# Expert loop re-pipelined one stage deeper, a third shared-expert unit moved ahead of it, and turn counts loaded earlier

A Trainium2 kernel in raw Bass, reviewed for correctness before it was run.

## The reference

~~~python
import numpy as np
import jax
import jax.numpy as jnp
def _softmax(x, axis=-1):
    return jax.nn.softmax(x, axis=axis)
def _gelu(x):
    return jax.nn.gelu(x, approximate=True)
def _silu(x):
    return jax.nn.silu(x)
def _sigmoid(x):
    return jax.nn.sigmoid(x)
def _layernorm(x, axis=-1, eps=1e-05):
    m = jnp.mean(x, axis=axis, keepdims=True)
    v = jnp.var(x, axis=axis, keepdims=True)
    return (x - m) / jnp.sqrt(v + eps)
def _scatter_add(tgt, idx, src, axis=0):
    return tgt.at[idx].add(src)
def _segment_sum(src, seg, n):
    return jax.ops.segment_sum(src, seg, n)
kernel_name = 'mk_xattn_ffn_d1_seqx_r8_1d90e1'
def setup_inputs(seed: int=0):
    np.random.seed(seed)
    _w = jnp.asarray
    def _rec_inputs():
        import jax
        import jax.numpy as jnp
        _rk = jax.random.key(seed)
        x = 0.5 + 0.2887 * jax.random.normal(jax.random.fold_in(_rk, 1), (4, 256, 256), jnp.float32)
        _lenS = 256 - jax.random.randint(jax.random.fold_in(_rk, 7), (4,), 0, max(1, 256 // 4) + 1, jnp.int32)
        _lenS2 = 256 - jax.random.randint(jax.random.fold_in(_rk, 8), (4,), 0, max(1, 256 // 4) + 1, jnp.int32)
        _ctx_512P = jax.random.normal(jax.random.fold_in(_rk, 11), (4, 16, 64), jnp.float32)
        _ctx_512c = jax.random.dirichlet(jax.random.fold_in(_rk, 511), 0.3 * jnp.ones((16,), jnp.float32), (4, 256))
        _ctx_512t = jnp.einsum('bsk,bkd->bsd', _ctx_512c, _ctx_512P)
        _ctx_512t = _ctx_512t * jax.lax.rsqrt(jnp.mean(jnp.square(_ctx_512t)) + 1e-12) * 0.953939
        ctx_512 = 7.22013e-05 + 1.00017 * (_ctx_512t + 0.3 * jax.random.normal(jax.random.fold_in(_rk, 611), (4, 256, 64), jnp.float32))
        _validS = jnp.arange(256)[None, :] < _lenS[:, None]
        _validS2 = jnp.arange(256)[None, :] < _lenS2[:, None]
        _causal = jnp.tril(jnp.ones((256, 256), dtype=bool))
        mask_SxS2_bk1 = jnp.broadcast_to(_validS2[0:1, :], (256, 256))
        mask_BxS2_bf0 = jnp.logical_not(jnp.ones((4, 256), dtype=bool))
        return (x, ctx_512, mask_SxS2_bk1, mask_BxS2_bf0)
    x, ctx_512, mask_SxS2_bk1, mask_BxS2_bf0 = _rec_inputs()
    def _L0_xattn_setup():
        import jax, jax.numpy as jnp
        import numpy as np
        B, S, H = (8, 256, 64)
        key = jax.random.key(seed)
        kq, kk, kqc, kwq, kwk = jax.random.split(key, 5)
        q = jax.random.normal(kq, (B, S, H), dtype=jnp.float32)
        k = jax.random.normal(kk, (B, S, H), dtype=jnp.float32)
        qc_score = jax.random.uniform(kqc, (B, S, S), dtype=jnp.float32)
        attn_mask = jnp.triu(jnp.ones((S, S), dtype=bool), k=1)
        key_padding_mask = jnp.zeros((B, S), dtype=bool)
        scale = 1.0 / np.sqrt(H)
        Wq = jax.random.normal(kwq, (H, H), dtype=jnp.float32) * scale
        Wk = jax.random.normal(kwk, (H, H), dtype=jnp.float32) * scale
        bq = jnp.zeros((H,), dtype=jnp.float32)
        bk = jnp.zeros((H,), dtype=jnp.float32)
        return {'q': q, 'k': k, 'attn_mask': attn_mask, 'key_padding_mask': key_padding_mask, 'qc_score': qc_score, 'Wq': Wq, 'bq': bq, 'Wk': Wk, 'bk': bk}
    _L0_xattn_all = _L0_xattn_setup()
    _L0_xattn_in = {k: v for k, v in _L0_xattn_all.items() if k in ('Wq', 'bq', 'Wk', 'bk')}
    del _L0_xattn_all
    def _L0_ffn_setup():
        import jax, jax.numpy as jnp
        import numpy as np
        B, T, D, E, F, K, ND = (2, 32, 256, 64, 64, 4, 4)
        H = F * K
        N_SHARED = 2
        key = jax.random.key(seed)
        ks = jax.random.split(key, 12)
        s = lambda k, shape: jax.random.normal(k, shape, jnp.float32) * 0.02
        x = jax.random.normal(ks[0], (B, T, D), jnp.float32)
        Wr = s(ks[1], (E, D))
        router_bias = jnp.zeros((E,), jnp.float32)
        affinity = s(ks[2], (E, ND))
        te_W1 = s(ks[3], (D // 2, D))
        te_b1 = jnp.zeros((D // 2,), jnp.float32)
        te_W2 = s(ks[4], (ND, D // 2))
        te_b2 = jnp.zeros((ND,), jnp.float32)
        Wg = s(ks[5], (E, D, F))
        Wu = s(ks[6], (E, D, F))
        Wd = s(ks[7], (E, F, D))
        Sg = s(ks[8], (N_SHARED, D, H))
        Su = s(ks[9], (N_SHARED, D, H))
        Sd = s(ks[10], (N_SHARED, H, D))
        return dict(x=x, Wr=Wr, router_bias=router_bias, affinity=affinity, te_W1=te_W1, te_b1=te_b1, te_W2=te_W2, te_b2=te_b2, Wg=Wg, Wu=Wu, Wd=Wd, Sg=Sg, Su=Su, Sd=Sd)
    _L0_ffn_all = _L0_ffn_setup()
    _L0_ffn_in = {k: v for k, v in _L0_ffn_all.items() if k in ('Wr', 'router_bias', 'affinity', 'te_W1', 'te_b1', 'te_W2', 'te_b2', 'Wg', 'Wu', 'Wd', 'Sg', 'Su', 'Sd')}
    del _L0_ffn_all
    return {'x': x, 'ctx_512': ctx_512, 'mask_SxS2_bk1': mask_SxS2_bk1, 'mask_BxS2_bf0': mask_BxS2_bf0, 'L0_xattn_Wq': _L0_xattn_in['Wq'], 'L0_xattn_bq': _L0_xattn_in['bq'], 'L0_xattn_Wk': _L0_xattn_in['Wk'], 'L0_xattn_bk': _L0_xattn_in['bk'], 'L0_ffn_Wr': _L0_ffn_in['Wr'], 'L0_ffn_router_bias': _L0_ffn_in['router_bias'], 'L0_ffn_affinity': _L0_ffn_in['affinity'], 'L0_ffn_te_W1': _L0_ffn_in['te_W1'], 'L0_ffn_te_b1': _L0_ffn_in['te_b1'], 'L0_ffn_te_W2': _L0_ffn_in['te_W2'], 'L0_ffn_te_b2': _L0_ffn_in['te_b2'], 'L0_ffn_Wg': _L0_ffn_in['Wg'], 'L0_ffn_Wu': _L0_ffn_in['Wu'], 'L0_ffn_Wd': _L0_ffn_in['Wd'], 'L0_ffn_Sg': _L0_ffn_in['Sg'], 'L0_ffn_Su': _L0_ffn_in['Su'], 'L0_ffn_Sd': _L0_ffn_in['Sd']}
def reference(x, ctx_512, mask_SxS2_bk1, mask_BxS2_bf0, L0_xattn_Wq, L0_xattn_bq, L0_xattn_Wk, L0_xattn_bk, L0_ffn_Wr, L0_ffn_router_bias, L0_ffn_affinity, L0_ffn_te_W1, L0_ffn_te_b1, L0_ffn_te_W2, L0_ffn_te_b2, L0_ffn_Wg, L0_ffn_Wu, L0_ffn_Wd, L0_ffn_Sg, L0_ffn_Su, L0_ffn_Sd):
    import jax
    import jax.numpy as jnp
    def _L0_xattn_ref(q, k, attn_mask, key_padding_mask, qc_score, Wq, bq, Wk, bk):
        import jax, jax.numpy as jnp
        import numpy as np
        B, S, H = (8, 256, 64)
        qp = jnp.einsum('bsh,oh->bso', q, Wq) + bq
        kp = jnp.einsum('bth,oh->bto', k, Wk) + bk
        scaling = jnp.asarray(float(H) ** (-0.5), dtype=qp.dtype)
        scores = jnp.einsum('bsh,bth->bst', qp, kp) * scaling
        scores = scores * qc_score
        mask = attn_mask[None, :, :] | key_padding_mask[:, None, :]
        scores = jnp.where(mask, -jnp.inf, scores)
        return jax.nn.softmax(scores, axis=-1)
    def _L0_ffn_ref(x, Wr, router_bias, affinity, te_W1, te_b1, te_W2, te_b2, Wg, Wu, Wd, Sg, Su, Sd):
        import jax, jax.numpy as jnp
        import numpy as np
        B, T, D, E, F, K, ND = (2, 32, 256, 64, 64, 4, 4)
        H = F * K
        N_SHARED = 2
        b, t, d = x.shape
        n = b * t
        flat = x.reshape(n, d)
        xm = x.mean(axis=1)
        h1 = jax.nn.gelu(xm @ te_W1.T + te_b1, approximate=False)
        task_dist = jax.nn.softmax(h1 @ te_W2.T + te_b2, axis=-1)
        dom = task_dist @ affinity.T
        logits = (flat @ Wr.T).reshape(b, t, E) + 0.5 * dom[:, None, :]
        logits = logits.reshape(n, E)
        scores = jax.nn.softmax(logits, axis=-1)
        _, topk_idx = jax.lax.top_k(logits + router_bias, K)
        topk_scores = jnp.take_along_axis(scores, topk_idx, axis=-1)
        topk_scores = topk_scores / (topk_scores.sum(-1, keepdims=True) + 1e-08)
        combine = jnp.zeros((n, E), x.dtype).at[jnp.arange(n)[:, None], topk_idx].add(topk_scores)
        g = jnp.einsum('nd,edf->enf', flat, Wg)
        u = jnp.einsum('nd,edf->enf', flat, Wu)
        h = jax.nn.silu(g) * u
        hw = h * combine.T[:, :, None]
        out = jnp.einsum('enf,efd->nd', hw, Wd)
        for i in range(Sg.shape[0]):
            sh = jax.nn.silu(flat @ Sg[i]) * (flat @ Su[i])
            out = out + sh @ Sd[i]
        return out.reshape(b, t, d)
    x = x + _L0_xattn_ref(ctx_512, ctx_512, mask_SxS2_bk1, mask_BxS2_bf0, _layernorm(x, axis=-1), L0_xattn_Wq, L0_xattn_bq, L0_xattn_Wk, L0_xattn_bk)
    x = x + _L0_ffn_ref(_layernorm(x, axis=-1), L0_ffn_Wr, L0_ffn_router_bias, L0_ffn_affinity, L0_ffn_te_W1, L0_ffn_te_b1, L0_ffn_te_W2, L0_ffn_te_b2, L0_ffn_Wg, L0_ffn_Wu, L0_ffn_Wd, L0_ffn_Sg, L0_ffn_Su, L0_ffn_Sd)
    return x
_drawn_inputs = setup_inputs
def setup_inputs(seed=0):
    import zlib
    import numpy as np
    out = dict(_drawn_inputs(seed))
    spreads = {'L0_xattn_bq': (0.0, 0.8),
     'L0_xattn_bk': (0.0, 0.8),
     'L0_ffn_router_bias': (0.0, 0.8),
     'L0_ffn_te_b1': (0.0, 2.0),
     'L0_ffn_te_b2': (0.0, 2.0)}
    factors = {'L0_ffn_Wr': 7.691,
     'L0_ffn_affinity': 8.0,
     'L0_ffn_te_W1': 182.265,
     'L0_ffn_te_W2': 8.0,
     'L0_ffn_Wg': 7.189,
     'L0_ffn_Wu': 7.097,
     'L0_ffn_Wd': 7.109,
     'L0_ffn_Sg': 6.796,
     'L0_ffn_Su': 6.7,
     'L0_ffn_Sd': 6.72}
    for name, (base, spread) in spreads.items():
        noise = np.random.default_rng([zlib.crc32(name.encode()), seed]).standard_normal(out[name].shape)
        drawn = base * np.exp(spread * noise) if base else spread * noise
        out[name] = jnp.asarray(drawn.astype(out[name].dtype))
    for name, factor in factors.items():
        out[name] = (out[name] * factor).astype(out[name].dtype)
    return out
~~~

## The kernel before

This version passed the check below.

Parts that the change does not touch are left out, as marked.

~~~python
from contextlib import ExitStack
import concourse.bass as bass
from concourse import mybir
F32 = mybir.dt.float32
F16 = mybir.dt.float16
BF16 = mybir.dt.bfloat16
I32 = mybir.dt.int32
U32 = mybir.dt.uint32
U8 = mybir.dt.uint8
ALU = mybir.AluOpType
ACT = mybir.ActivationFunctionType
AX = mybir.AxisListType
P = 128
B, S, D = 4, 256, 256
H = 64
E, F, K, ND = 64, 64, 4, 4
NSH, HSH = 2, 256
N = B * S
NT = N // P
TPB = S // P
DC = D // P
HB = P // 2
NP = E // 2
OT = 16
MAXOV = 32
NG = 2 * MAXOV
ND2 = (NP + OT) // 2
SLOTS = (NP + MAXOV) * P
STEP = N
NJ = NT * K
GJ = 2 * K
BIG = 1e30
SENTINEL = -3e38
CHOSEN = 3e38
ROUND = 12582912.0
SKIP = 5001.0
EPS = 1e-5
XD = 3
XB = 2 * XD
YD = 3
GROUP_W = DC * 2 * F + D // 2
G0, G1 = 0, DC * 2 * F
LG_BANK = (4, 6)
NC = 8
EARLY = 2
NR = NJ // GJ
def build_xattn_moe(nc, x, proj, amask, kmask, router, task, b2, rbias, shared, w, out):
    z_dram = nc.dram_tensor("z_rows", (N, D), F32, kind="Internal").ap()
    y_dram = nc.dram_tensor("y_slots", (SLOTS, D), I32, kind="Internal").ap()
    with ExitStack() as ctx:
        def sb(name, shape, dt=F32):
            return ctx.enter_context(nc.sbuf_tensor(name, shape, dt))
        def sem(name):
            return ctx.enter_context(nc.semaphore(name))
        w_sb = sb("w_sb", [P, E, GROUP_W])
        wgu_v = w_sb[:, :, G0:G1].rearrange("p e (c n) -> p e c n", c=DC)
        shared_sb = sb("shared_sb", [P, NSH * 2 * DC * HSH + NSH * DC * D])
        sgu_sb = shared_sb[:, 0:NSH * 2 * DC * HSH].rearrange("p (i g c h) -> p i g c h", i=NSH, g=2, c=DC)
        sd_sb = shared_sb[:, NSH * 2 * DC * HSH:].rearrange("p (q d) -> p q d", d=D)
        proj_sb = sb("proj_sb", [P, N + 2 * H + 2])
# ... lines 61 to 76 left out
        qkT = sb("qkT", [P, 2, N])
        sgu_v = qkT[:, :, :].rearrange("p a (r n) -> p a r n", r=2)
        sc = sb("sc", [P, 2, TPB, S])
        kneg = z[:, 0:B, :].rearrange("p b t -> p (b t)")
        aneg = z[:, B:B + TPB, :]
        xg = sb("xg", [P, XB, D])
        xgT = sb("xgT", [P, 2, 2, DC, P])
        sg = sb("sg", [P, 2, 2, F])
        hh = sb("hh", [P, 2, 2, 2, F])
        hT = sb("hT", [P, 2, 2, P])
        ysb = sb("ysb", [P, YD, 2, D])
        tok_now = sb("tok_now", [P, 2], U32)
        ident = sb("ident", [P, P])
# ... lines 90 to 147 left out
        banks = ctx.enter_context(nc.psum_tensor("pb", [P, 8, 512], F32))
# ... lines 149 to 176 left out
        xT_ps, xT_sb, tok_set, gu_ps, silu_ok, h_ok, hT_ps, hT_sb, y_ps, y_sb = (
            sem("xT_ps"), sem("xT_sb"), sem("tok_set"), sem("gu_ps"), sem("silu_ok"), sem("h_ok"), sem("hT_ps"),
            sem("hT_sb"), sem("y_ps"), sem("y_sb"))
        zeroed = sem("zeroed")
        y_out = [sem(f"y_out{n}") for n in range(YD)]
        back = [sem(f"back{n}") for n in range(NC)]
        pick_ok, w_step = sem("pick_ok"), sem("w_step")
        down_ps, mixed, shared_in, out_ok = sem("down_ps"), sem("mixed"), sem("shared_in"), sem("out_ok")
        def x_rows(dram, b):
            return dram[b * S:(b + 1) * S, :].rearrange("(c p) d -> p c d", p=P)
        def turn_count(eng):
            eng.wait_ge(turns_step, 3)
            return eng.value_load(turns[0:1, 0:1], min_val=1, max_val=(MAXOV - OT) // 2)
        units = [(0, 0, 0), (0, 0, 1), (0, 1, 0), (1, 0, 0), (1, 1, 0), (0, 1, 1), (1, 0, 1), (1, 1, 1)]
        block = ctx.enter_context(nc.Block())
        @block.sync
        def _(sp):
            sp.dma_start(proj_sb[0:H, :], proj).then_inc(ld_proj, 16)
            sp.dma_start(xs[:, 0:TPB, :], x_rows(x, 0)).then_inc(ld_x[0], 16)
            sp.dma_start(kmask_sb[:, :], kmask.partition_broadcast(P)).then_inc(ld_kmask, 16)
            sp.dma_start(amask_sb[:, :, :], amask.rearrange("(c p) t -> p c t", p=P)).then_inc(ld_mask, 16)
            for b in range(1, B):
                sp.dma_start(xs[:, TPB * b:TPB * (b + 1), :], x_rows(x, b)).then_inc(ld_x[b], 16)
            sp.dma_start(router_sb[:, :], router).then_inc(ld_router, 16)
            sp.dma_start(aff_sb[:, :], task).then_inc(ld_task, 16)
            sp.dma_start(b2_sb[:, :], b2.partition_broadcast(B)).then_inc(ld_b2, 16)
            sp.dma_start(rb_sb[:, :], rbias.partition_broadcast(P)).then_inc(ld_rb, 16)
            sp.dma_start(shared_sb[:, :], shared).then_inc(ld_shared, 16)
            def load_weights(n):
                sp.dma_start(w_sb[:, 8 * n:8 * (n + 1), :], w[8 * n:8 * (n + 1), :, :].rearrange("e p n -> p e n")).then_inc(ld_w[n], 16)
            for n in range(4):
                load_weights(n)
            for b in range(B):
                sp.wait_ge(z_ok, TPB * (b + 1))
                sp.dma_start(x_rows(z_dram, b), z[:, TPB * b:TPB * (b + 1), :]).then_inc(z_out, 16)
                load_weights(4 + b)
            def store(at, ring):
                return sp.dma_start(y_dram[at, :].rearrange("(i p) d -> p i d", p=P), ysb[:, ring, :, :].bitcast(I32))
            def experts_of(place):
                _, vals = nc.values_load_multi_w_load_instructions(
                    group_e[0:1, place], engines=[mybir.EngineType.SP], min_val=0, max_val=E - 1,
                    skip_runtime_bounds_check_because="VectorE has bounded the expert of every group by E - 1")
                return list(vals)
            def reload(entry, expert):
                return sp.dma_start(w_sb[:, entry, :], w[bass.ds(expert, 1), :, :].rearrange("o p n -> p (o n)"))
            for d in range(ND2):
                sp.wait_ge(y_sb, d + 1)
                store(slice(2 * d * P, 2 * (d + 1) * P), d % YD).then_inc(y_out[d % YD], 16)
                if d == 0:
                    sp.wait_ge(at_ok, 2)
                if d < OT + 2 and d % 2 == 0:
                    pair = experts_of(slice(2 * d, 2 * d + 4))
                if d < OT + 2:
                    for h in range(2):
                        reload(2 * d + h, pair[2 * (d % 2) + h]).then_inc(ld_over[d // 2], 16)
            n_turns = turn_count(sp)
            with sp.Fori(0, n_turns) as turn:
                sp.wait_ge(y_sb, turn + (ND2 + 1))
                store(bass.ds(turn * (2 * P) + 2 * ND2 * P, 2 * P), ND2 % YD).then_inc(y_out[ND2 % YD], 16)
                later = experts_of(bass.ds(turn * 4 + (2 * OT + 4), 4))
                for h in range(4):
                    reload(2 * OT + h, later[h]).then_inc(ld_over[OT // 2], 16)
            sp.wait_ge(mixed, K)
            sp.wait_ge(ld_over[OT // 2], n_turns * 64 + 64)
            for i in range(NT):
                sp.wait_ge(mixed, (i + 1) * K)
                sp.wait_ge(shared_in, i + 1)
                sp.dma_start(out[i * P:(i + 1) * P, :], xs[:, i, :]).then_inc(out_ok, 16)
            sp.wait_ge(out_ok, 16 * NT)
        @block.gpsimd
        def _(pool):
# ... lines 248 to 254 left out
            g.iota(e_step[:, :], [[STEP, E]], base=0, channel_multiplier=0, allow_small_or_imprecise_dtypes=True).then_inc(step_ok, 1)
            pool.wait_ge(const_ok, 3)
            g.affine_select(out=ident[:, :], in_=ident[:, :], compare_op=ALU.not_equal, fill=1.0, base=0,
                            pattern=[[-1, P]], channel_multiplier=1).then_inc(const_ok, 1)
            g.affine_select(out=tri[:, :], in_=ones_bf[:, :], compare_op=ALU.is_ge, fill=0.0, base=0,
                            pattern=[[1, P]], channel_multiplier=-1).then_inc(const_ok, 1)
            g.memset(tri_less[:, :], float(HB)).then_inc(const_ok, 1)
            pool.wait_ge(const_ok, 8)
            g.affine_select(out=tri_less[:, :], in_=tri_less[:, :], compare_op=ALU.is_gt, fill=0.0, base=0,
                            pattern=[[1, E]], channel_multiplier=-1).then_inc(const_ok, 1)
            def add_masks(b):
                if b == 0:
                    pool.wait_ge(aneg_ok, 1)
                    pool.wait_ge(mask_ok, 1)
                g.tensor_tensor(mb[:, :, b, :], aneg, kneg[:, b * S:(b + 1) * S].unsqueeze(1).broadcast_to([P, TPB, S]),
                                ALU.add).then_inc(mask_ok, 1)
            for b in range(B):
                t = slice(TPB * b, TPB * (b + 1))
                pool.wait_ge(var1, b + 1)
                g.tensor_tensor(rstd1[:, t], veps[:, 0, t], mhalf[:, t], ALU.pow).then_inc(rstd1_ok, 1)
                if b >= 1:
# ... lines 276 to 279 left out
            for b in range(B):
                pool.wait_ge(var2, b + 1)
                t = slice(TPB * b, TPB * (b + 1))
                g.tensor_tensor(rstd2[:, t], veps[:, 1, t], mhalf[:, t], ALU.pow).then_inc(rstd2_ok, 1)
            pool.wait_ge(lmax_ok, 1)
            g.tensor_tensor(logit[:, :, :], logit[:, :, :], lmax[:, :].unsqueeze(2).broadcast_to([P, NT, E]),
                            ALU.subtract).then_inc(lsub_ok, 1)
            pool.wait_ge(z_out, 16 * B)
            pool.wait_ge(zeroed, 1)
            pool.wait_ge(tok_step, 3)
            for t in range(2 * ND2):
                n = t % XB
                if t >= XB:
                    pool.wait_ge(xT_ps, t // 2 - XD + 1)
                if t == NP:
                    pool.wait_ge(tok_step, 5)
                which = tok[:, t:t + 1] if t < NP else tok_over[:, t - NP:t - NP + 1]
                g.indirect_dma_start(xg[:, n, :], None, z_dram, bass.IndirectOffsetOnAxis(ap=which, axis=0),
                                     bounds_check=N - 1, oob_is_err=False).then_inc(got[n], 16)
            pool.wait_ge(xT_ps, ND2 - XD + 1)
            turn_no = ctx.enter_context(pool.register("turn_no"))
            pool.reg_mov(turn_no, 1)
            n_turns = turn_count(pool)
            with pool.Fori(0, n_turns) as _:
                pool.wait_ge(tok_set, turn_no)
                pool.reg_add(turn_no, turn_no, 1)
                for i in range(2):
                    n = 2 * (ND2 % XD) + i
                    g.indirect_dma_start(xg[:, n, :], None, z_dram, bass.IndirectOffsetOnAxis(ap=tok_now[:, i:i + 1], axis=0),
                                         bounds_check=N - 1, oob_is_err=False).then_inc(got[n], 16)
            for n in range(YD):
                more = n_turns * 16 if n == ND2 % YD else 0
                pool.wait_ge(y_out[n], more + 16 * ((ND2 - 1 - n) // YD + 1))
            last_row = n_turns * (2 * P) + (2 * ND2 * P - 1)
            pool.wait_ge(slotf, 5)
            for j in range(NJ):
                if j >= NC:
                    pool.wait_ge(mixed, j - NC + 1)
                g.indirect_dma_start(z[:, j % NC, :].bitcast(I32), None, y_dram,
                                     bass.IndirectOffsetOnAxis(ap=slot_i[:, 0, j:j + 1].bitcast(U32), axis=0),
                                     bounds_check=last_row, oob_is_err=False).then_inc(back[j % NC], 16)
        def evac_zT(act, b):
            act.wait_ge(zT_ps, b + 1)
            for c in range(DC):
                nc.scalar.activation(zT[:, c, b * S:(b + 1) * S], pb[b][:, c * S:(c + 1) * S], ACT.Identity,
                                     accum_out=zsum[:, c, b:b + 1]).then_inc(zT_sb, 1)
        @block.scalar
        def _(act):
            a = nc.scalar
            for blk in range(2):
                if blk == 1:
                    act.wait_ge(ld_mask, 16)
                    a.activation(aneg, amask_sb[:, :, :], ACT.Identity, scale=-BIG).then_inc(aneg_ok, 1)
                act.wait_ge(proj_ps, blk + 1)
                for w in range(2):
                    a.activation(qkT[0:H, w, blk * 512:(blk + 1) * 512], pb[blk][w * H:(w + 1) * H, :], ACT.Identity,
                                 bias=proj_sb[0:H, N + 2 * H + w:N + 2 * H + w + 1]).then_inc(qk_sb, 1)
            def centre(b):
                act.wait_ge(nmr1_ok, b + 1)
                for i in range(TPB * b, TPB * (b + 1)):
                    a.activation(qc[:, i, :], xs[:, i, :], ACT.Identity, bias=nmr1[:, i:i + 1], scale=rstd1[:, i:i + 1]).then_inc(qc_ok, 1)
            def normalise(b):
                act.wait_ge(nmr2_ok, b + 1)
                for c in range(TPB):
                    i = TPB * b + c
                    a.activation(z[:, i, :], xs[:, i, :], ACT.Identity, bias=nmr2[:, i:i + 1], scale=rstd2[:, i:i + 1]).then_inc(z_ok, 1)
            centre(0)
            centre(1)
# ... lines 348 to 366 left out
            act.wait_ge(task_dve, 3)
            a.activation(tl[:, 1, :], tl[:, 0, :], ACT.Exp, bias=ts_[:, 1:2], accum_out=ts_[:, 2:3]).then_inc(task_exp, 1)
            for half in range(2):
                act.wait_ge(lb_ok, 2 + half)
                a.activation(logit[:, 4 * half:4 * half + 4, :],
                             pb[LG_BANK[half]][:, 0:4 * E].rearrange("p (i e) -> p i e", e=E), ACT.Identity).then_inc(logit_sb, 1)
            act.wait_ge(lsub_ok, 1)
            a.activation(logit[:, :, :], logit[:, :, :], ACT.Exp).then_inc(lexp_ok, 1)
            def unit(n):
                act.wait_ge(unit_ps, n + 1)
                if n >= 2:
                    act.wait_ge(unit_h, n - 1)
                bank = 2 * (n % 2)
                a.activation(sgu_v[:, 0, n % 2, :], pb[bank][:, :], ACT.Silu).then_inc(unit_sb, 1)
                if n < EARLY:
                    a.activation(sgu_v[:, 1, n % 2, :], pb[bank + 1][:, :], ACT.Identity).then_inc(unit_sb, 1)
            def value(r, tiles, base):
                n = r % 2
                act.wait_ge(onehot, 2 * (base + r) + 1)
                if base + r >= 2:
                    act.wait_ge(listed, base + r - 1)
                for c in range(GJ // K):
                    i = r * GJ // K + c
                    a.activation(oh_val[:, n, 0:tiles, c * K:(c + 1) * K], oh_tile[:, n, 0:tiles, c * K:(c + 1) * K], ACT.Identity,
                                 scale=tok_no[:, i:i + 1]).then_inc(valued, 1)
            unit(0)
            for r in range(NR):
                value(r, NP, 0)
            for n in range(1, EARLY):
                unit(n)
            def gate(d, n):
                act.wait_ge(gu_ps, d + 1)
                a.activation(sg[:, n, :, :], pb[2 + n][:, 0:4 * F].rearrange("p (i f) -> p i f", i=2)[:, :, 0:F], ACT.Silu).then_inc(silu_ok, 1)
            def evac_hT(d, n):
                act.wait_ge(hT_ps, d + 1)
                a.activation(hT[:, n, :, :], pb[2 + n][:, 256:512].rearrange("p (i n) -> p i n", i=2), ACT.Identity).then_inc(hT_sb, 1)
            def evac_y(d, ring):
                act.wait_ge(y_ps, d + 1)
                for i in range(2):
                    ins = a.activation(ysb[:, ring, i, :].rearrange("p (h c) -> p h c", h=2), banks[:, 4:6, i * P:(i + 1) * P], ACT.Identity)
                ins.then_inc(y_sb, 1)
            for d in range(ND2):
                if d >= 2:
                    act.wait_ge(h_ok, d - 1)
                gate(d, d % 2)
                if d >= 1:
                    if d > YD:
                        act.wait_ge(y_out[(d - 1) % YD], 16 * ((d - 1) // YD))
                    evac_y(d - 1, (d - 1) % YD)
                if d >= 2:
                    act.wait_ge(y_ps, d - 1)
                evac_hT(d, d % 2)
                if d < NR:
                    value(d, MAXOV, NR)
            act.wait_ge(y_out[(ND2 - 1) % YD], 16 * ((ND2 - 1) // YD))
            evac_y(ND2 - 1, (ND2 - 1) % YD)
            n_turns = turn_count(act)
            with act.Fori(0, n_turns) as turn:
                d, n, ring = turn + ND2, ND2 % 2, ND2 % YD
                act.wait_ge(h_ok, d)
                gate(d, n)
                act.wait_ge(y_ps, d)
                evac_hT(d, n)
                act.wait_ge(y_out[ring], turn * 16 + 16 * (ND2 // YD))
                evac_y(d, ring)
            for n in range(EARLY, len(units)):
                unit(n)
        @block.vector
        def _(dve):
            v = nc.vector
            v.memset(xg[:, :, :], 0.0).then_inc(zeroed, 1)
            v.memset(group_e[:, :], 0).then_inc(at_ok, 1)
            v.memset(tok_over[:, MAXOV:], 0).then_inc(tok_step, 1)
            def stats(b):
                t = slice(TPB * b, TPB * (b + 1))
# ... lines 442 to 576 left out
            def tokens(dst, src, tiles, rounds, step):
                dve.wait_ge(listed, rounds)
                v.tensor_scalar(empty[:, 0:tiles], src, 0.0, SKIP, ALU.is_equal, ALU.mult).then_inc(tok_step, 1)
                dve.wait_ge(tok_step, step + 1)
                v.scalar_tensor_tensor(dst, src, -1.0, empty[:, 0:tiles], ALU.add, ALU.add).then_inc(tok_step, 1)
            def needs():
                dve.wait_ge(count_ps, 1)
# ... lines 584 to 646 left out
                pk = pick[:, :].rearrange("p (i k) -> p i k", k=K)
                v.tensor_reduce(zden[:, 1, :], pk, AX.X, ALU.add).then_inc(w_step, 1)
                dve.wait_ge(w_step, 2)
                v.scalar_tensor_tensor(zden[:, 2, :], zden[:, 0, :], 1e-8, zden[:, 1, :], ALU.mult, ALU.add).then_inc(w_step, 1)
                dve.wait_ge(w_step, 3)
                v.reciprocal(zden[:, 0, :], zden[:, 2, :]).then_inc(w_step, 1)
                dve.wait_ge(w_step, 4)
                v.tensor_tensor(wgt[:, :].rearrange("p (i k) -> p i k", k=K), pk,
                                zden[:, 0, :].unsqueeze(2).broadcast_to([P, NT, K]), ALU.mult).then_inc(w_step, 1)
            def unit(n):
                i, hc, blk = units[n]
                dve.wait_ge(unit_sb, 2 * n + 2 if n < EARLY else EARLY + n + 1)
                u = sgu_v[:, 1, n % 2, :] if n < EARLY else pb[2 * (n % 2) + 1][:, :]
                v.tensor_tensor(hsh[:, 2 * i + hc, blk * 512:(blk + 1) * 512], sgu_v[:, 0, n % 2, :], u,
                                ALU.mult).then_inc(unit_h, 1)
            for n in range(EARLY):
                unit(n)
            def evac_xT(d, n):
                dve.wait_ge(xT_ps, d + 1)
                v.tensor_copy(xgT[:, n, :, :, :].rearrange("p i c n -> p (i c n)"), pb[n][:, :]).then_inc(xT_sb, 1)
            def hidden(d, n):
                dve.wait_ge(silu_ok, d + 1)
                up = pb[2 + n][:, 0:4 * F].rearrange("p (i f) -> p i f", i=2)[:, :, F:2 * F]
                for k in range(2):
                    ins = v.tensor_tensor(hh[:, n, :, k, :], sg[:, n, :, :], up, ALU.mult)
                ins.then_inc(h_ok, 1)
            evac_xT(0, 0)
            evac_xT(1, 1)
            for d in range(ND2):
                if d >= 2:
                    dve.wait_ge(hT_ps, d - 1)
                hidden(d, d % 2)
                if d + 2 < ND2:
                    dve.wait_ge(gu_ps, d + 1)
                    evac_xT(d + 2, d % 2)
                if d == 0:
                    group_experts()
                if d < NR:
                    one_hot(d, MAXOV, lanes, NR, NP)
                if d == NR:
                    dve.wait_ge(lexp_ok, 1)
                    dve.wait_ge(z_out, 16 * B)
                    v.tensor_reduce(zden[:, 0, :], logit[:, :, :], AX.X, ALU.add).then_inc(w_step, 1)
                    tokens(tok_over[:, 0:MAXOV], pb[6][:, 192:192 + MAXOV], MAXOV, 2 * NR, 3)
                    dve.wait_ge(tok_step, 5)
                    v.tensor_copy(tok_now[:, :], tok_over[:, OT:OT + 2]).then_inc(tok_set, 1)
                if NR < d <= NR + NJ // 2:
                    pick_choice(2 * (d - NR - 1))
                    pick_choice(2 * (d - NR - 1) + 1)
                if d == NR + NJ // 2 + 1:
                    weights_of_choices()
            n_turns = turn_count(dve)
            with dve.Fori(0, n_turns) as turn:
                d, n = turn + ND2, ND2 % 2
                dve.wait_ge(gu_ps, d)
                evac_xT(d, n)
                v.tensor_copy(tok_now[:, :], tok_over[:, bass.ds(turn * 2 + (OT + 2), 2)]).then_inc(tok_set, 1)
                dve.wait_ge(hT_ps, d)
                hidden(d, n)
            def add_choice(j):
                i, k = j // K, j % K
                dve.wait_ge(back[j % NC], 16 * (j // NC + 1))
                if k:
                    dve.wait_ge(mixed, j)
# ... lines 711 to 714 left out
            def add_shared(i):
                dve.wait_ge(down_ps, i + 1)
                dve.wait_ge(mixed, min(K * (i + 1), NJ - 1))
                v.tensor_tensor(xs[:, i, :], pb[4 + i % 4][:, 0:D], xs[:, i, :], ALU.add).then_inc(shared_in, 1)
            unit(EARLY)
            unit(EARLY + 1)
            dve.wait_ge(w_step, 5)
            for i in range(NT):
                for j in range(i * K, (i + 1) * K):
                    if j == NJ - 1:
                        add_shared(NT - 3)
                        add_shared(NT - 2)
                        add_shared(NT - 1)
                    add_choice(j)
                if EARLY + 2 + i < len(units):
                    unit(EARLY + 2 + i)
                if 2 <= i < NT - 1:
                    add_shared(i - 2)
        @block.tensor
        def _(pe):
            t = nc.tensor
            pe.wait_ge(ld_proj, 16)
            for blk in range(2):
                t.matmul(pb[blk][:, :], proj_sb[0:H, N:N + 2 * H], proj_sb[0:H, blk * 512:(blk + 1) * 512],
                         start=True, stop=True).then_inc(proj_ps, 1)
            for b in range(B):
                pe.wait_ge(qk_sb, 2 * (b // 2 + 1))
                for c in range(TPB):
                    q0 = b * S + c * P
                    ins = t.matmul(pb[4 + b][:, c * S:(c + 1) * S], qkT[0:H, 0, q0:q0 + P], qkT[0:H, 1, b * S:(b + 1) * S],
                                   start=True, stop=True)
                ins.then_inc(score_ps, 1)
            pe.wait_ge(const_ok, 9)
            def logits(b):
                pe.wait_ge(zT_sb, DC * (b + 1))
                if b == 0:
                    pe.wait_ge(ld_router, 16)
                if b % 2 == 0:
                    pe.wait_ge(score_x, LG_BANK[b // 2] - 3)
                for c in range(TPB):
                    i = TPB * b + c
                    for h in range(DC):
                        t.matmul(pb[LG_BANK[b // 2]][:, i % 4 * E:(i % 4 + 1) * E], zT[:, h, i * P:(i + 1) * P], wr_sb[:, h, :],
                                 start=(i % 4 == 0 and h == 0), stop=False, skip_group_check=True)
            def unit(n, g, halves=(0, 1)):
                i, hc, blk = units[n]
                if n == 0 and g == 0 and 0 in halves:
                    pe.wait_ge(ld_shared, 16)
                if 2 <= n < EARLY + 2:
                    pe.wait_ge(unit_sb, 2 * (n - 1))
                elif n >= EARLY + 2:
                    pe.wait_ge(unit_h, n - 1)
                for h in halves:
                    ins = t.matmul(pb[2 * (n % 2) + g][:, :], sgu_sb[:, i, g, h, hc * P:(hc + 1) * P],
                                   zT[:, h, blk * 512:(blk + 1) * 512], start=(h == 0), stop=(h == DC - 1),
                                   skip_group_check=True)
                if g and 1 in halves:
                    ins.then_inc(unit_ps, 1)
            for b in range(B):
                pe.wait_ge(z_ok, TPB * (b + 1))
                for h in range(DC):
                    for c in range(TPB):
                        i = TPB * b + c
                        ins = t.transpose(pb[b][:, h * S + c * P:h * S + (c + 1) * P], z[:, i, h::DC], ident[:, :])
                ins.then_inc(zT_ps, 1)
                if b >= 1:
                    logits(b - 1)
            pe.wait_ge(zT_sb, DC * B)
            pe.wait_ge(score_x, B)
            for h in range(DC):
                ins = t.matmul(pb[5][:, 0:B], te1_sb[:, h, :], zsum[:, h, :], start=(h == 0), stop=(h == DC - 1))
            ins.then_inc(h1_ps, 1)
            pe.wait_ge(h1_ok, 1)
            t.matmul(pb[5][0:B, 16:16 + ND], h1[:, :], te2_sb, start=True, stop=True).then_inc(tl_ps, 1)
# ... lines 789 to 793 left out
            for b in range(B):
                ins = t.matmul(pb[LG_BANK[b // 2]][:, b % 2 * TPB * E:(b % 2 + 1) * TPB * E].rearrange("p (i e) -> p i e", e=E),
                               tdT[:, b:b + 1].broadcast_to([ND, P]), aff_sb[:, :].unsqueeze(1).broadcast_to([ND, TPB, E]),
                               start=False, stop=(b % 2 == 1), skip_group_check=True)
                if b % 2:
                    ins.then_inc(logit_ps, 1)
            unit(0, 0)
            pe.wait_ge(step_ok, 1)
            pe.wait_ge(score_x, B)
# ... lines 803 to 806 left out
            for i in range(NT - 1):
                ins = t.matmul(pb[7][:, (i + 1) * E:].rearrange("p (i e) -> p i e", e=E), ones_bf[:, :],
                               chosen[:, i, :].unsqueeze(1).broadcast_to([P, NT - 1 - i, E]),
                               start=False, stop=(i == NT - 2), skip_group_check=True)
            ins.then_inc(rank_ps, 1)
            pe.wait_ge(logit_sb, 2)
            for i in range(NT):
                ins = t.matmul(pb[5][0:E, 0:P], chosen[:, i, :], ones_bf[:, :], start=(i == 0), stop=(i == NT - 1))
            ins.then_inc(count_ps, 1)
            unit(0, 1)
            unit(1, 0)
            def list_tokens(r, tiles, base, col):
                pe.wait_ge(onehot, 2 * (base + r + 1))
                pe.wait_ge(valued, 2 * (base + r + 1))
                for j in range(GJ):
                    ins = t.matmul(pb[6][:, col:col + tiles], oh_lane[:, r % 2, :, j], oh_val[:, r % 2, 0:tiles, j],
                                   start=(r == 0 and j == 0), stop=(r == NR - 1 and j == GJ - 1), skip_group_check=True)
                ins.then_inc(listed, 1)
            for r in range(NR):
                list_tokens(r, NP, 0, 128)
# ... lines 827 to 832 left out
            t.matmul(pb[5][0:1, 260:261], need_bf[:, 0:1], ones_bf[0:E, 0:1], start=True, stop=True,
                     skip_group_check=True).then_inc(base_ps, 1)
            unit(1, 1)
            def split_x(d, n, ring):
                for i in range(2):
                    for h in range(DC):
                        ins = t.transpose(pb[n][:, (i * DC + h) * P:(i * DC + h + 1) * P], xg[:, 2 * ring + i, h::DC], ident[:, :])
                ins.then_inc(xT_ps, 1)
            def gate_up(d, n, entry):
                for i in range(2):
                    for c in range(DC):
                        for h in range(2):
                            own = slice(h * HB, (h + 1) * HB)
                            ins = t.matmul(pb[2 + n][own, i * 2 * F:(i + 1) * 2 * F], xgT[:, n, i, c, own], wgu_v[:, entry + 2 * i + h, c, :],
                                           start=(c == 0), stop=(c == DC - 1), skip_group_check=True)
                ins.then_inc(gu_ps, 1)
            def turn_h(d, n):
                for i in range(2):
                    ins = t.transpose(pb[2 + n][:, 256 + i * P:256 + (i + 1) * P], hh[:, n, i, :, :].rearrange("p k f -> p (k f)"), ident[:, :])
                ins.then_inc(hT_ps, 1)
            def down(d, n, entry):
                for i in range(2):
                    for h in range(2):
                        own = slice(h * HB, (h + 1) * HB)
                        for r in range(2):
                            rows = slice(r * HB, (r + 1) * HB)
                            ins = t.matmul(pb[4 + r][own, i * P:(i + 1) * P], hT[rows, n, i, own], w_sb[rows, entry + 2 * i + h, G1:],
                                           start=True, stop=True, skip_group_check=True)
                ins.then_inc(y_ps, 1)
            def entry_of(d):
                return 4 * d if d < NP // 2 else 4 * d - 2 * NP
            def x_here(d):
                for i in range(2):
                    pe.wait_ge(got[2 * (d % XD) + i], 16 * (d // XD + 1))
            pe.wait_ge(unit_sb, 2)
            x_here(0)
            split_x(0, 0, 0)
            x_here(1)
            split_x(1, 1, 1)
            pe.wait_ge(unit_sb, 2 * EARLY)
            for d in range(ND2):
                pe.wait_ge(xT_sb, d + 1)
                if d >= 2:
                    pe.wait_ge(hT_sb, d - 1)
                if d < NP // 2:
                    if d % 2 == 0:
                        pe.wait_ge(ld_w[d // 2], 16)
                else:
                    pe.wait_ge(ld_over[d - NP // 2], 64)
                gate_up(d, d % 2, entry_of(d))
                if d + 2 < ND2:
                    x_here(d + 2)
                    split_x(d + 2, d % 2, (d + 2) % XD)
                if d >= 1:
                    pe.wait_ge(hT_sb, d)
                    if d >= 2:
                        pe.wait_ge(y_sb, d - 1)
                    down(d - 1, (d - 1) % 2, entry_of(d - 1))
                pe.wait_ge(h_ok, d + 1)
                turn_h(d, d % 2)
                if d == 0:
                    pe.wait_ge(cmp_ok, 2)
                    pe.wait_ge(slot_ok, 1)
                    t.matmul(pb[7][0:1, 0:NG], ones_bf[0:E, 0:1], cmp[:, :], start=True, stop=True,
                             skip_group_check=True).then_inc(expert_ps, 1)
                if 1 <= d <= NR:
                    list_tokens(d - 1, MAXOV, NR, 192)
            pe.wait_ge(hT_sb, ND2)
            pe.wait_ge(y_sb, ND2 - 1)
            down(ND2 - 1, (ND2 - 1) % 2, entry_of(ND2 - 1))
            n_turns = turn_count(pe)
            with pe.Fori(0, n_turns) as turn:
                d, n = turn + ND2, ND2 % 2
                for i in range(2):
                    pe.wait_ge(got[2 * (ND2 % XD) + i], turn * 16 + 16 * (ND2 // XD + 1))
                pe.wait_ge(xT_sb, d)
                split_x(d, n, ND2 % XD)
                pe.wait_ge(ld_over[OT // 2], turn * 64 + 64)
                pe.wait_ge(hT_sb, d)
                pe.wait_ge(xT_sb, d + 1)
                gate_up(d, n, 2 * OT)
                pe.wait_ge(h_ok, d + 1)
                turn_h(d, n)
                pe.wait_ge(turns_step, 3)
                pe.wait_ge(hT_sb, d + 1)
                pe.wait_ge(y_sb, d)
                down(d, n, 2 * OT)
            end = n_turns + ND2
            pe.wait_ge(xT_sb, end)
            pe.wait_ge(hT_sb, end)
            def shared_out(i):
                if i >= 4:
                    pe.wait_ge(shared_in, i - 3)
                for q in range(NSH * DC):
                    ins = t.matmul(pb[4 + i % 4][:, 0:D], hsh[:, q, i * P:(i + 1) * P], sd_sb[:, q, :],
                                   start=(q == 0), stop=(q == NSH * DC - 1))
                ins.then_inc(down_ps, 1)
            for blk in range(2):
                for n in range(*((EARLY, 5), (5, len(units)))[blk]):
                    unit(n, 0)
                    unit(n, 1)
                pe.wait_ge(unit_h, (5, len(units))[blk])
                if blk == 0:
                    pe.wait_ge(y_sb, end)
                for i in range(blk * NT // 2, (blk + 1) * NT // 2):
                    shared_out(i)
def kernel(x, ctx_512, mask_SxS2_bk1, mask_BxS2_bf0, L0_xattn_Wq, L0_xattn_bq, L0_xattn_Wk, L0_xattn_bk,
# ... lines 940 to 965 left out
    aps = {k: nc.dram_tensor(f"in_{k}", v.shape, mybir.dt.from_np(v.dtype), kind="ExternalInput").ap() for k, v in arrays.items()}
    out = nc.dram_tensor("out", (N, D), F32, kind="ExternalOutput").ap()
# ... lines 968 to 971 left out
~~~

## The change

The change takes latency off TensorE in the expert loop. It transposes the hidden tile of `d - 1` after `gate_up(d)` and runs `down` two tiles behind, so that PE no longer waits for VectorE and ScalarE inside a step. A third shared-expert unit runs before the loop in banks 4 and 6, filling the time in which tokens are gathered. Each engine also reads the number of overflow turns early rather than at the entry of its dynamic loop.

~~~diff
--- before.py
+++ after.py
@@ -41,9 +41,10 @@
 GROUP_W = DC * 2 * F + D // 2
 G0, G1 = 0, DC * 2 * F
 LG_BANK = (4, 6)
 NC = 8
-EARLY = 2
+EARLY = 3
+UNIT_BANKS = ((0, 1), (2, 3), (4, 6), (2, 3), (0, 1), (2, 3), (0, 1), (2, 3))
 NR = NJ // GJ
 def build_xattn_moe(nc, x, proj, amask, kmask, router, task, b2, rbias, shared, w, out):
     z_dram = nc.dram_tensor("z_rows", (N, D), F32, kind="Internal").ap()
     y_dram = nc.dram_tensor("y_slots", (SLOTS, D), I32, kind="Internal").ap()
@@ -218,8 +219,9 @@
                     skip_runtime_bounds_check_because="VectorE has bounded the expert of every group by E - 1")
                 return list(vals)
             def reload(entry, expert):
                 return sp.dma_start(w_sb[:, entry, :], w[bass.ds(expert, 1), :, :].rearrange("o p n -> p (o n)"))
+            n_turns = turn_count(sp)
             for d in range(ND2):
                 sp.wait_ge(y_sb, d + 1)
                 store(slice(2 * d * P, 2 * (d + 1) * P), d % YD).then_inc(y_out[d % YD], 16)
                 if d == 0:
@@ -228,9 +230,8 @@
                     pair = experts_of(slice(2 * d, 2 * d + 4))
                 if d < OT + 2:
                     for h in range(2):
                         reload(2 * d + h, pair[2 * (d % 2) + h]).then_inc(ld_over[d // 2], 16)
-            n_turns = turn_count(sp)
             with sp.Fori(0, n_turns) as turn:
                 sp.wait_ge(y_sb, turn + (ND2 + 1))
                 store(bass.ds(turn * (2 * P) + 2 * ND2 * P, 2 * P), ND2 % YD).then_inc(y_out[ND2 % YD], 16)
                 later = experts_of(bass.ds(turn * 4 + (2 * OT + 4), 4))
@@ -288,8 +289,10 @@
             pool.wait_ge(zeroed, 1)
             pool.wait_ge(tok_step, 3)
             for t in range(2 * ND2):
                 n = t % XB
+                if t == XB:
+                    n_turns = turn_count(pool)
                 if t >= XB:
                     pool.wait_ge(xT_ps, t // 2 - XD + 1)
                 if t == NP:
                     pool.wait_ge(tok_step, 5)
@@ -298,9 +301,8 @@
                                      bounds_check=N - 1, oob_is_err=False).then_inc(got[n], 16)
             pool.wait_ge(xT_ps, ND2 - XD + 1)
             turn_no = ctx.enter_context(pool.register("turn_no"))
             pool.reg_mov(turn_no, 1)
-            n_turns = turn_count(pool)
             with pool.Fori(0, n_turns) as _:
                 pool.wait_ge(tok_set, turn_no)
                 pool.reg_add(turn_no, turn_no, 1)
                 for i in range(2):
@@ -375,12 +377,12 @@
             def unit(n):
                 act.wait_ge(unit_ps, n + 1)
                 if n >= 2:
                     act.wait_ge(unit_h, n - 1)
-                bank = 2 * (n % 2)
-                a.activation(sgu_v[:, 0, n % 2, :], pb[bank][:, :], ACT.Silu).then_inc(unit_sb, 1)
+                gate_bank, up_bank = UNIT_BANKS[n]
+                a.activation(sgu_v[:, 0, n % 2, :], pb[gate_bank][:, :], ACT.Silu).then_inc(unit_sb, 1)
                 if n < EARLY:
-                    a.activation(sgu_v[:, 1, n % 2, :], pb[bank + 1][:, :], ACT.Identity).then_inc(unit_sb, 1)
+                    a.activation(sgu_v[:, 1, n % 2, :], pb[up_bank][:, :], ACT.Identity).then_inc(unit_sb, 1)
             def value(r, tiles, base):
                 n = r % 2
                 act.wait_ge(onehot, 2 * (base + r) + 1)
                 if base + r >= 2:
@@ -404,24 +406,30 @@
                 act.wait_ge(y_ps, d + 1)
                 for i in range(2):
                     ins = a.activation(ysb[:, ring, i, :].rearrange("p (h c) -> p h c", h=2), banks[:, 4:6, i * P:(i + 1) * P], ACT.Identity)
                 ins.then_inc(y_sb, 1)
+            def free_y(d):
+                if d >= YD:
+                    act.wait_ge(y_out[d % YD], 16 * (d // YD))
+            n_turns = turn_count(act)
             for d in range(ND2):
                 if d >= 2:
                     act.wait_ge(h_ok, d - 1)
                 gate(d, d % 2)
                 if d >= 1:
-                    if d > YD:
-                        act.wait_ge(y_out[(d - 1) % YD], 16 * ((d - 1) // YD))
-                    evac_y(d - 1, (d - 1) % YD)
+                    if d >= 3:
+                        act.wait_ge(y_ps, d - 2)
+                    evac_hT(d - 1, (d - 1) % 2)
                 if d >= 2:
-                    act.wait_ge(y_ps, d - 1)
-                evac_hT(d, d % 2)
+                    free_y(d - 2)
+                    evac_y(d - 2, (d - 2) % YD)
                 if d < NR:
                     value(d, MAXOV, NR)
-            act.wait_ge(y_out[(ND2 - 1) % YD], 16 * ((ND2 - 1) // YD))
-            evac_y(ND2 - 1, (ND2 - 1) % YD)
-            n_turns = turn_count(act)
+            act.wait_ge(y_ps, ND2 - 2)
+            evac_hT(ND2 - 1, (ND2 - 1) % 2)
+            for d in range(ND2 - 2, ND2):
+                free_y(d)
+                evac_y(d, d % YD)
             with act.Fori(0, n_turns) as turn:
                 d, n, ring = turn + ND2, ND2 % 2, ND2 % YD
                 act.wait_ge(h_ok, d)
                 gate(d, n)
@@ -655,12 +663,13 @@
                                 zden[:, 0, :].unsqueeze(2).broadcast_to([P, NT, K]), ALU.mult).then_inc(w_step, 1)
             def unit(n):
                 i, hc, blk = units[n]
                 dve.wait_ge(unit_sb, 2 * n + 2 if n < EARLY else EARLY + n + 1)
-                u = sgu_v[:, 1, n % 2, :] if n < EARLY else pb[2 * (n % 2) + 1][:, :]
+                u = sgu_v[:, 1, n % 2, :] if n < EARLY else pb[UNIT_BANKS[n][1]][:, :]
                 v.tensor_tensor(hsh[:, 2 * i + hc, blk * 512:(blk + 1) * 512], sgu_v[:, 0, n % 2, :], u,
                                 ALU.mult).then_inc(unit_h, 1)
-            for n in range(EARLY):
+            n_turns = turn_count(dve)
+            for n in range(EARLY - 1):
                 unit(n)
             def evac_xT(d, n):
                 dve.wait_ge(xT_ps, d + 1)
                 v.tensor_copy(xgT[:, n, :, :, :].rearrange("p i c n -> p (i c n)"), pb[n][:, :]).then_inc(xT_sb, 1)
@@ -670,8 +679,9 @@
                 for k in range(2):
                     ins = v.tensor_tensor(hh[:, n, :, k, :], sg[:, n, :, :], up, ALU.mult)
                 ins.then_inc(h_ok, 1)
             evac_xT(0, 0)
+            unit(EARLY - 1)
             evac_xT(1, 1)
             for d in range(ND2):
                 if d >= 2:
                     dve.wait_ge(hT_ps, d - 1)
@@ -694,9 +704,8 @@
                     pick_choice(2 * (d - NR - 1))
                     pick_choice(2 * (d - NR - 1) + 1)
                 if d == NR + NJ // 2 + 1:
                     weights_of_choices()
-            n_turns = turn_count(dve)
             with dve.Fori(0, n_turns) as turn:
                 d, n = turn + ND2, ND2 % 2
                 dve.wait_ge(gu_ps, d)
                 evac_xT(d, n)
@@ -725,10 +734,10 @@
                         add_shared(NT - 3)
                         add_shared(NT - 2)
                         add_shared(NT - 1)
                     add_choice(j)
-                if EARLY + 2 + i < len(units):
-                    unit(EARLY + 2 + i)
+                if 1 <= i and EARLY + 1 + i < len(units):
+                    unit(EARLY + 1 + i)
                 if 2 <= i < NT - 1:
                     add_shared(i - 2)
         @block.tensor
         def _(pe):
@@ -759,14 +768,12 @@
             def unit(n, g, halves=(0, 1)):
                 i, hc, blk = units[n]
                 if n == 0 and g == 0 and 0 in halves:
                     pe.wait_ge(ld_shared, 16)
-                if 2 <= n < EARLY + 2:
-                    pe.wait_ge(unit_sb, 2 * (n - 1))
-                elif n >= EARLY + 2:
+                if n >= EARLY + 2:
                     pe.wait_ge(unit_h, n - 1)
                 for h in halves:
-                    ins = t.matmul(pb[2 * (n % 2) + g][:, :], sgu_sb[:, i, g, h, hc * P:(hc + 1) * P],
+                    ins = t.matmul(pb[UNIT_BANKS[n][g]][:, :], sgu_sb[:, i, g, h, hc * P:(hc + 1) * P],
                                    zT[:, h, blk * 512:(blk + 1) * 512], start=(h == 0), stop=(h == DC - 1),
                                    skip_group_check=True)
                 if g and 1 in halves:
                     ins.then_inc(unit_ps, 1)
@@ -863,14 +870,18 @@
                 return 4 * d if d < NP // 2 else 4 * d - 2 * NP
             def x_here(d):
                 for i in range(2):
                     pe.wait_ge(got[2 * (d % XD) + i], 16 * (d // XD + 1))
-            pe.wait_ge(unit_sb, 2)
+            pe.wait_ge(tok_step, 2)
+            unit(2, 0)
+            unit(2, 1)
+            n_turns = turn_count(pe)
+            pe.wait_ge(unit_sb, 4)
             x_here(0)
             split_x(0, 0, 0)
             x_here(1)
             split_x(1, 1, 1)
-            pe.wait_ge(unit_sb, 2 * EARLY)
+            pe.wait_ge(unit_h, EARLY)
             for d in range(ND2):
                 pe.wait_ge(xT_sb, d + 1)
                 if d >= 2:
                     pe.wait_ge(hT_sb, d - 1)
@@ -879,29 +890,32 @@
                         pe.wait_ge(ld_w[d // 2], 16)
                 else:
                     pe.wait_ge(ld_over[d - NP // 2], 64)
                 gate_up(d, d % 2, entry_of(d))
+                if d >= 1:
+                    pe.wait_ge(h_ok, d)
+                    turn_h(d - 1, (d - 1) % 2)
                 if d + 2 < ND2:
                     x_here(d + 2)
                     split_x(d + 2, d % 2, (d + 2) % XD)
-                if d >= 1:
-                    pe.wait_ge(hT_sb, d)
-                    if d >= 2:
-                        pe.wait_ge(y_sb, d - 1)
-                    down(d - 1, (d - 1) % 2, entry_of(d - 1))
-                pe.wait_ge(h_ok, d + 1)
-                turn_h(d, d % 2)
+                if d >= 2:
+                    pe.wait_ge(hT_sb, d - 1)
+                    if d >= 3:
+                        pe.wait_ge(y_sb, d - 2)
+                    down(d - 2, d % 2, entry_of(d - 2))
                 if d == 0:
                     pe.wait_ge(cmp_ok, 2)
                     pe.wait_ge(slot_ok, 1)
                     t.matmul(pb[7][0:1, 0:NG], ones_bf[0:E, 0:1], cmp[:, :], start=True, stop=True,
                              skip_group_check=True).then_inc(expert_ps, 1)
                 if 1 <= d <= NR:
                     list_tokens(d - 1, MAXOV, NR, 192)
-            pe.wait_ge(hT_sb, ND2)
-            pe.wait_ge(y_sb, ND2 - 1)
-            down(ND2 - 1, (ND2 - 1) % 2, entry_of(ND2 - 1))
-            n_turns = turn_count(pe)
+            pe.wait_ge(h_ok, ND2)
+            turn_h(ND2 - 1, (ND2 - 1) % 2)
+            for d in range(ND2 - 2, ND2):
+                pe.wait_ge(hT_sb, d + 1)
+                pe.wait_ge(y_sb, d)
+                down(d, d % 2, entry_of(d))
             with pe.Fori(0, n_turns) as turn:
                 d, n = turn + ND2, ND2 % 2
                 for i in range(2):
                     pe.wait_ge(got[2 * (ND2 % XD) + i], turn * 16 + 16 * (ND2 // XD + 1))
~~~

## The check

The check is the build for the chip, then a run in the instruction-level simulator with its race detector on. The run must end, and the outputs must be finite and agree with the reference within bounds. The ways it can end:

A. it passes
B. a data race: two accesses to the same memory (SBUF, PSUM or DRAM) that nothing orders, a PSUM bank conflict among them
C. a semaphore race: a wait that different increments can meet, or an increment or clear that is not ordered with a wait and can change what the wait sees
D. deadlock or hang: instructions wait on each other for ever, whether the build finds the cycle, the simulator stops, or the run times out
E. NaN or inf turns up in an output or on the way
F. wrong values: finite, but they differ from the reference by more than the check allows
G. a read of memory that was never written or still holds another tile's data, or an access out of bounds
H. the build refuses the kernel: no space, an operand or instruction that the hardware rules do not allow, or a check of the builder such as low-precision accumulation
I. the chip stops the program with an error

## The review, before the run

**PSUM bank 6 (least trust).** `UNIT_BANKS[2]` is `(4, 6)`, so `unit(2, 1)` overwrites all 512 columns of `pb[6]`. Columns from 128 on hold the sums of `list_tokens(r, NP, 0, 128)`, which VectorE turns into `tok`.

`tokens` reads `src` twice. The first read is `v.tensor_scalar(empty..., src, ...)`. The second is `v.scalar_tensor_tensor(dst, src, -1.0, empty...)`.

The `tok_step` counts are:
- The memset of `tok_over` makes 1.
- The first read makes 2.
- The second read makes 3.

Other lines confirm this. The pool waits for 3 before it uses `tok`. The overflow call passes `step` 3 and ends at 5.

The new guard on PE is `pe.wait_ge(tok_step, 2)`. It orders only the first read before PE. `unit` has no wait of its own for n = 2, because its test is now `n >= EARLY + 2`. The four matmuls of `unit(2, 0)` and `unit(2, 1)` therefore follow at once. The write of `pb[6]` is unordered with the second read, on the same bytes and in the same bank. ScalarE's later read of the `up` half is exposed in the same way.

One thing could close this. PE waits earlier for `need_bf`, so if VectorE runs `tokens(tok, ...)` before `needs()`, that wait covers both reads. The call order is in lines left out. `needs` depends only on `count_ps`, which is ready before the listing, so it fits naturally before `tokens`. An added wait also suggests that nothing else ordered the pair.

**Bank 4.** The logits were copied out before `pe.wait_ge(logit_sb, 2)`. The first `down` comes after `pe.wait_ge(unit_h, EARLY)`, which implies that ScalarE has read banks 4 and 6. Safe.

**Banks 0 to 3 before the loop.** `unit_sb` 4 frees banks 0 and 1 for `split_x`. `unit_sb` 4 also frees banks 2 and 3 for `gate_up`. VectorE runs `evac_xT(0, 0)` before `unit(2)`, and PE issues both splits before waiting for `unit_h`, so there is no cycle.

**Expert loop buffers.**
- `gate_up(d)` waits for `hT_sb` d-1, so the transpose of d-2 has left that bank. `h_ok` d-1 was met one trip earlier.
- `turn_h(d-1)` waits for `h_ok` d. `hidden(d)` waits for `hT_ps` d-1 before it rewrites `hh`.
- `evac_hT(d-1)` waits for `y_ps` d-2, so `down(d-3)` has read that `hT` slot.
- `down(d-2)` waits for `hT_sb` d-1 and `y_sb` d-2. `free_y(d)` keeps the old ring counts.
- The tail finishes `turn_h(23)`, `down(22)` and `down(23)`. `hT_sb` and `y_sb` reach 24, as the dynamic loop expects.

**Weight reloads.** Trip 16+j needs `y_sb` 2j+2, and 14+j are available by then. That holds for j up to 7, so the extra lag does not deadlock.

**Lists.** At trip 4 VectorE waits for `listed` 8. PE reaches it with `onehot` 16 and `valued` 16 from trip 3. Safe.

**Late units.** `unit_sb` is 6 after three early units, and then n+4, which equals `EARLY + n + 1`. Units 5, 6 and 7 wait for `unit_h` 4, 5 and 6, the previous user of each bank pair. VectorE runs 3 and 4, then 5 to 7 at i = 1 to 3. Block 0 uses units 0, 2, 3 and 4, so `unit_h` 5 is right.

**Turn counts.** All engines now need `turns_step` 3 before or early in the loop. If `group_experts()` at d == 0 produced it, VectorE would hang on itself. The total comes from a PE matmul before the loop, so an earlier producer is likely.

**Numerics and shapes.** The arithmetic is unchanged. `hsh[:, 1, 0:512]` is written earlier, which is harmless unless it aliases a live buffer in lines not shown.

Chances: A 18%, B 70%, C 2%, D 5%, E 1%, F 2%, G 1%, H 1%, I 0%.

Forecast: B.

## The result

The version failed with a data race.

~~~text
PsumBankConflict: PSUM bank conflict (core 0): PE WRITE(pb) and the earlier DVE READ(pb) both use PSUM bank 6, partitions 0-31, and nothing orders them: the earlier instruction is DVE instruction #148 and engine PE is only synchronized with DVE instructions through #147. Two engines may not access one 2048-byte PSUM bank within the same 32-partition quadrant at the same time, reads included and whether or not their bytes overlap (here partitions 0-127 on DVE and 0-127 on PE): the bank is one single-ported RAM per partition and the hardware does not arbitrate. On trn2 the NEFF runs to completion and NRT reports TRAINIUM_NC_ERROR_TYPE_PSUM_COLLISION (NRT_EXEC_COMPLETED_WITH_ERR, code 1004), a colliding read can return corrupted data and a colliding Activation or DVE write is mostly dropped; measured for every pairing of a PE write, an Activation read or write and a DVE read or write in one block, clean across quadrants and across banks. Order the two with a semaphore wait, or put them on different banks. (neuron-cc's scheduler fences such pairs, in a pass concourse does not run; Tile serializes the accesses to each PSUM bank.)
Prior Instruction I-1466 : DVE TensorScalarPtr wait:S[tok_step]>=2 out=[dt.uint32@tok_set:[[32, 128], [1, 32]]] in=[dt.float32@pb_set+3200:[[4096, 128], [1, 32]], -1, dt.float32@empty_set:[[32, 128], [1, 32]]] op0=AluOpType.add reverse0=False op1=AluOpType.add reverse1=False apply_transpose=False is_tensor_scalar_addr=False is_scalar_tensor_tensor=True is_tensor_tensor_scan=False negate_second_output=False  update:S[tok_step]++1
Current Instruction I-2089 :  PE Matmult out=[dt.float32@pb_set+3072:[[4096, 128], [1, 512]]] in=[dt.float32@zT_set:[[2048, 128], [1, 512]], dt.float32@shared_sb_set+640:[[3072, 128], [1, 128]]] start_tensor_calc=True stop_tensor_calc=False tile_size=(128, 128) tile_position=(0, 0) 
~~~

## The repair

A later version passed the same check. Against the failing version:

~~~diff
--- before.py
+++ after.py
@@ -865,19 +865,19 @@
                             rows = slice(r * HB, (r + 1) * HB)
                             ins = t.matmul(pb[4 + r][own, i * P:(i + 1) * P], hT[rows, n, i, own], w_sb[rows, entry + 2 * i + h, G1:],
                                            start=True, stop=True, skip_group_check=True)
                 ins.then_inc(y_ps, 1)
             def entry_of(d):
                 return 4 * d if d < NP // 2 else 4 * d - 2 * NP
             def x_here(d):
                 for i in range(2):
                     pe.wait_ge(got[2 * (d % XD) + i], 16 * (d // XD + 1))
-            pe.wait_ge(tok_step, 2)
+            pe.wait_ge(tok_step, 3)
             unit(2, 0)
             unit(2, 1)
             n_turns = turn_count(pe)
             pe.wait_ge(unit_sb, 4)
             x_here(0)
             split_x(0, 0, 0)
             x_here(1)
             split_x(1, 1, 1)
             pe.wait_ge(unit_h, EARLY)
~~~

## Why

The fault is the count in `pe.wait_ge(tok_step, 2)`, the only new guard before `unit(2, 0)` and `unit(2, 1)`.

Before the change, unit 2 used banks 0 and 1 and ran after the expert loop. Now `UNIT_BANKS[2]` is `(4, 6)`, so `unit(2, 1)` writes all 512 columns of `pb[6]`. Columns from 128 on hold the sums of `list_tokens(r, NP, 0, 128)`. VectorE turns those sums into token numbers in `tokens`, which reads `src` twice:

- `v.tensor_scalar(empty[:, 0:tiles], src, 0.0, SKIP, ...)` raises `tok_step`.
- `v.scalar_tensor_tensor(dst, src, -1.0, empty[:, 0:tiles], ...)` raises `tok_step` again.

`v.memset(tok_over[:, MAXOV:], 0)` has already made the count 1. The first read makes it 2 and the second makes it 3. A wait for 2 therefore covers the first read only. VectorE's second read waits for 2 as well, so one increment releases both PE and that read.

The message agrees on each point:

- The prior instruction carries `wait:S[tok_step]>=2`, adds -1 and then `empty_set`, and writes `tok_set`. It is the second read.
- Its input starts at `pb_set+3200`. Bank 6 starts at 6 × 512 = 3072, so this is column 128, with 32 columns.
- The current instruction writes 512 columns from `pb_set+3072`. Its weights start at `shared_sb_set+640`, which is 512 for g = 1 plus 128 for hc = 1, with i = 0 and h = 0. The zT operand has no offset, so blk is 0. `units[2]` is `(0, 1, 0)`, so this is the first matmul of `unit(2, 1)`.
- PE "is only synchronized with DVE instructions through #147", and the second read is #148. By the wait and the code order, #147 is the first read.

The last point also settles what lines left out might have done. No other wait that PE had passed, the one for `need_bf` included, covered the second read. `unit` adds none for n = 2, because its test is now `n >= EARLY + 2`.

The repair changes one line, to `pe.wait_ge(tok_step, 3)`. Only completion of the second read brings the count to 3, so the last use of the list is over before PE writes bank 6. The version with it passed the same check. This is a cure: it adds the missing order between the last reader and the next writer. ScalarE's read of bank 6 was already ordered: for n = 2 it also waits for `unit_h` 1, which VectorE raises in `unit(0)`, after both reads in its code order.

The deeper loop pipeline, the earlier turn counts and the rest of `UNIT_BANKS` did not need to change. Only the bank 6 half of unit 2 needed the stronger wait. Moving the wait between `unit(2, 0)` and `unit(2, 1)` would order the same pair (not run).

The evidence does not show whether token numbers would have come out wrong, because the run stopped at the conflict.

## On a chip

It could do harm: the Trainium skill's page "PSUM — Partial Sum Buffer" says the hardware does not arbitrate between engines in one bank and quadrant, that the run ends with status 1004, and that a colliding read mostly returns wrong data. By the code the matmul also overwrites the 32 columns being read, so a late read would take shared-expert values for token numbers. Two matmuls of `unit(2, 0)` into bank 4 stand between the wait and the conflicting write, so how often the accesses would meet on a chip is not shown.

## The review in hindsight

The forecast was right, and the review named the place as "PSUM bank 6 (least trust)". The deciding step was to count `tok_step` through every increment, 1 for the memset and then one for each of two reads, and to set that count against `pe.wait_ge(tok_step, 2)`: "orders only the first read before PE". It checked the count against other waits: the pool's 3, and the 5 reached after the overflow call.

It also named one thing that could have rescued the code, an earlier PE wait for `need_bf`. It gave a sound reason to doubt that: `needs` depends on `count_ps`, which PE raises before it lists tokens.

One argument was weak. "An added wait also suggests that nothing else ordered the pair" proves nothing about order, since a redundant wait looks the same. The forecast did not rest on it alone. One remark was wrong: ScalarE's later read was not exposed in the same way, because `act.wait_ge(unit_h, n - 1)` puts it after VectorE's `unit(0)`, which follows both reads.

## What to carry to other kernels

When work is moved into a PSUM bank that another engine still reads, find the last instruction that reads the bank and wait for the count which that instruction's own increment produces. A helper that reads its source in two instructions may raise its semaphore twice, so list every increment from the first memset on before choosing the number. Check by whole bank and 32-partition quadrant: reads count, and disjoint columns do not help.
